# A change to a kernel

A Trainium2 kernel in raw Bass. Each change is traced through the code before it is run; then its result is given, and at the end why.

## The inputs

From the reference program:

~~~python
kernel_name = 'mk_gnn_preln_d4_gnn_r32_ae6f91'
~~~

The reference program's inputs, by name, type and shape:

~~~text
x: float32 [96, 1024]
src: int32 [1536]
dst: int32 [1536]
edge_type_5: int32 [1536]
edge_weight: float32 [1536]
L0_gnn_edge_type_weights: float32 [4]
L0_gnn_wq: float32 [1024, 1024]
L0_gnn_bq: float32 [1024]
L0_gnn_wk: float32 [1024, 1024]
L0_gnn_bk: float32 [1024]
L0_gnn_wv: float32 [1024, 1024]
L0_gnn_bv: float32 [1024]
L0_gnn_wiq: float32 [1024, 1024]
L0_gnn_biq: float32 [1024]
L0_gnn_wik: float32 [1024, 1024]
L0_gnn_bik: float32 [1024]
L0_gnn_wiv: float32 [1024, 1024]
L0_gnn_biv: float32 [1024]
L0_gnn_wo: float32 [1024, 1024]
L0_gnn_bo: float32 [1024]
L1_gnn_bias: float32 [1024]
L2_gnn_W: float32 [1024, 1024]
L2_gnn_b: float32 [1024]
L3_gnn_W1: float32 [1024, 256]
L3_gnn_b1: float32 [256]
L3_gnn_W2: float32 [256, 1024]
L3_gnn_b2: float32 [1024]
~~~

## The kernel

This version passes the check below.

~~~python
from contextlib import ExitStack
import concourse.bass as bass
from concourse import mybir
N = 96
D = 1024
H = 16
DH = D // H
MID = 256
E = 1536
P = 128
KT = D // P
EC = E // P
HALF = 512
ETYPES = 4
EPS = 1e-5
SCALE = DH ** -0.5
NEG = 1.0e30
TPC = 2
CW = TPC * D
LAYERS = ["q", "k", "v", "iq", "ik", "iv", "o", "W"]
CPL = KT // TPC
C_W1 = len(LAYERS) * CPL
C_W2 = C_W1 + 1
NCHUNK = C_W2 + 1
WHOLE = {0, 1, 2, 22}
SPLIT = [c for c in range(NCHUNK) if c not in WHOLE]
RAW_RING = 6
SPLIT_RING = 5
WARM_UP = 12
KEEP_BUSY = (8, 9, 9)
def gnn_kernel(nc, x, weights, bias_t, bias_rows, b1_row, edge_cols, edge_w, edge_rows, type_w, out):
    f32, f32r, bf16, i32 = (mybir.dt.float32, mybir.dt.float32r, mybir.dt.bfloat16, mybir.dt.int32)
    ALU = mybir.AluOpType
    ACT = mybir.ActivationFunctionType
    AX = mybir.AxisListType
    ctx = ExitStack()
    with ctx:
        def sb(name, shape, dt=f32):
            return ctx.enter_context(nc.sbuf_tensor(name, shape, dt))
        def sem(name):
            return ctx.enter_context(nc.semaphore(name))
        raw = sb("raw", [P, RAW_RING, CW])
        w_hi = sb("w_hi", [P, SPLIT_RING, CW], f32r)
        w_lo = sb("w_lo", [P, SPLIT_RING, CW], f32r)
        set_a, set_b, set_c = ((sb(f"{n}_hi", [P, KT, N], f32r), sb(f"{n}_lo", [P, KT, N], f32r))
                               for n in ("set_a", "set_b", "set_c"))
        parts_of = {"h": set_a, "v": set_a, "ag": set_a, "q": set_b, "attn": set_b, "ah3": set_b,
                    "k": set_c, "ah2": set_c}
        h_t = sb("h_t", [P, KT, N])
        z_t = sb("z_t", [P, KT, N])
        xa = sb("xa", [N, D])
        xb = sb("xb", [N, D])
        u = sb("u", [N, D])
        y_sb = sb("y_sb", [N, D])
        arena = sb("arena", [P, 4096])
        onehot = arena[:, :].bitcast(bf16)
        dst_oh = onehot[:, 0:2304].rearrange("p (c a n) -> p c a n", c=EC, a=2)
        src_oh = onehot[:, 2304:6912].rearrange("p (c a n) -> p c a n", c=EC, a=4)
        probs = arena[0:N, 0:1536].rearrange("p (h m) -> p h m", h=H)
        q2t = arena[:, 1536:2304].rearrange("p (k n) -> p k n", k=KT)
        k2t = arena[:, 2304:3072].rearrange("p (k n) -> p k n", k=KT)
        probs_t = arena[0:N, 1536:3072].rearrange("p (h m) -> p h m", h=H)
        v2 = arena[0:N, 3072:4096]
        b_l2 = arena[0:N, 0:D]
        b2_tile = arena[0:N, 3072:4096]
        bt = sb("bt", [P, 6, KT])
        b1 = sb("b1", [1, MID])
        ecol_i = sb("ecol_i", [P, 3, EC], i32)
        ecol = sb("ecol", [P, 3, EC])
        ew = sb("ew", [P, EC])
        ew_parts = sb("ew_parts", [P, 3, EC], bf16)
        ew_rest = sb("ew_rest", [P, 2, EC])
        erow_i = sb("erow_i", [2, E], i32)
        erow = y_sb[0:2, :].bitcast(bf16)[:, 0:E]
        coef = sb("coef", [2, P], bf16)
        cell = sb("cell", [P, EC])
        later = sb("later", [P, P], bf16)
        junk = z_t[:].rearrange("p k n -> p (k n)").bitcast(bf16)
        n_later = sb("n_later", [P, EC])
        digit = sb("digit", [P, EC])
        tw = sb("tw", [P, ETYPES])
        spa = sb("spa", [P, ETYPES])
        spb = sb("spb", [P, ETYPES])
        sp = sb("sp", [P, ETYPES])
        code = sb("code", [P, EC])
        vtmp = sb("vtmp", [P, EC])
        vtmp2 = sb("vtmp2", [P, EC])
        iota_i = sb("iota_i", [P, N], i32)
        iota = sb("iota", [P, N])
        ident = sb("ident", [P, P])
        ones = sb("ones", [P, N])
        eps_t = sb("eps_t", [P, 1])
        table = sb("table", [P, 1])
        stats = sb("stats", [N, 4, 4, 6])
        mv = sb("mv", [N, 4, 2])
        std = sb("std", [N, 4])
        rstd = sb("rstd", [N, 4])
        cnt = sb("cnt", [N, 2, N])
        deg = sb("deg", [N, 2])
        dsq = sb("dsq", [N, 2])
        dinv = sb("dinv", [N, 2])
        half_a = sb("half_a", [N, 2, N])
        a2t = sb("a2t", [N, N])
        a3t = sb("a3t", [N, N])
        a_s = sb("a_s", [N, N])
        a2_sum = sb("a2_sum", [N, 1])
        w96t = sb("w96t", [N, N])
        mask = sb("mask", [N, N])
        cls = sb("cls", [N, N])
        cls_i = sb("cls_i", [N, N], i32)
        mtmp = sb("mtmp", [N, N])
        nmx = sb("nmx", [N, H])
        sm = sb("sm", [N, H])
        rs = sb("rs", [N, H])
        u1t = sb("u1t", [N, N])
        hid = y_sb[:, 0:MID]
        ps = ctx.enter_context(nc.psum_tensor("ps", [P, 8, HALF], f32))
        def place(h):
            return 4 * (2 * (h // 8) + h % 2) + h % 8 // 2
        def y_ps(i):
            return ps[0:N, 2 * i:2 * i + 2, :]
        PARTS = [(0, MID, MID + HALF), (1, MID + HALF, D), (2, 0, MID)]
        SL = [slice(a, b) for _, a, b in PARTS]
        def part_ps(i):
            bank, a, b = PARTS[i]
            return ps[0:N, bank, 0:b - a]
        raw_in = [sem(f"raw_in{i}") for i in range(RAW_RING)]
        hi_done = sem("hi_done")
        lo_done = sem("lo_done")
        chunk_used = sem("chunk_used")
        consts = sem("consts")
        S = {}
        def ev(name):
            if name not in S:
                S[name] = sem(name)
            return S[name]
        y_slot = {"q": 0, "k": 1, "v": 0, "iq": 1, "ik": 0, "iv": 1}
        block = ctx.enter_context(nc.Block())
        def raw_slot(c):
            return c % RAW_RING
        def wait_raw(eng, c):
            eng.wait_ge(raw_in[raw_slot(c)], 16 * (c // RAW_RING + 1))
        def split_index(c):
            return SPLIT.index(c)
        def columns(tile):
            return slice(0, CW) if tile is None else slice(tile * D, (tile + 1) * D)
        tr_order = ["q", "k", "v", "iq", "ik"]
        bias_of = {"q": 0, "k": 1, "v": 2, "iq": 3, "ik": 4}
        NCONST = 5 + EC
        @block.sync
        def _(sp_):
            sp_.dma_start(xa[:], x).then_inc(ev("x_in"), 16)
            for c in range(NCHUNK):
                old = c - RAW_RING
                if old >= 0:
                    if old in WHOLE:
                        sp_.wait_ge(chunk_used, old + 1)
                    else:
                        sp_.wait_ge(lo_done, TPC * (split_index(old) + 1))
                sp_.dma_start(raw[:, raw_slot(c), :], weights[c]).then_inc(raw_in[raw_slot(c)], 16)
                if c == 23:
                    sp_.wait_ge(ev("tr_h"), 2)
                    sp_.dma_start(u[:], bias_rows[0:1, :].partition_broadcast(N)).then_inc(ev("bo_in"), 16)
                if c == 27:
                    sp_.wait_ge(ev("tr_ik"), 2)
                    sp_.dma_start(y_sb[:], bias_rows[1:2, :].partition_broadcast(N)).then_inc(ev("l1b_in"), 16)
                if c == 29:
                    sp_.wait_ge(ev("probs_tr"), 4)
                    sp_.dma_start(b_l2, bias_rows[2:3, :].partition_broadcast(N)).then_inc(ev("l2b_in"), 16)
                if c == 31:
                    sp_.wait_ge(ev("attn_mm"), 4)
                    sp_.dma_start(b2_tile, bias_rows[3:4, :].partition_broadcast(N)).then_inc(ev("b2_in"), 16)
            sp_.wait_ge(ev("result"), 2)
            sp_.dma_start(out[:, MID:D], xa[:, MID:D]).then_inc(ev("stored0"), 16)
            sp_.wait_ge(ev("stored0"), 16)
        @block.gpsimd
        def _(pool):
            pool.iota(iota_i[:], pattern=[[1, N]], base=0, channel_multiplier=0).then_inc(consts, 1)
            pool.memset(ident[:], 0.0).then_inc(consts, 1)
            pool.memset(later[:], 1.0).then_inc(consts, 1)
            pool.wait_ge(consts, 3)
            pool.affine_select(out=ident[:], in_=ident[:], compare_op=ALU.not_equal, fill=1.0, base=0,
                               pattern=[[-1, P]], channel_multiplier=1).then_inc(consts, 1)
            pool.affine_select(out=later[:], in_=later[:], compare_op=ALU.is_gt, fill=0.0, base=0,
                               pattern=[[1, P]], channel_multiplier=-1).then_inc(consts, 1)
            for c in range(EC):
                pool.memset(digit[:, c:c + 1], 16.0 ** c).then_inc(consts, 1)
            pool.wait_ge(ev("ecol_f"), 1)
            step = ev("code_step")
            steps = [0]
            def chained(ins):
                steps[0] += 1
                ins.then_inc(step, 1)
                pool.wait_ge(step, steps[0])
            for t in range(ETYPES + 1):
                k = (t - 1) % ETYPES
                dst = code if t == 0 else vtmp
                chained(pool.tensor_scalar(dst[:], ecol[:, 2, :], float(t), 2.0 ** k, ALU.is_equal, ALU.mult))
                if t:
                    chained(pool.tensor_tensor(code[:], code[:], vtmp[:], ALU.add))
            pool.wait_ge(consts, NCONST)
            chained(pool.tensor_tensor(code[:], code[:], digit[:], ALU.mult))
            pool.wait_ge(ev("ew_in"), 16)
            chained(pool.tensor_copy(ew_parts[:, 0, :], ew[:]))
            chained(pool.tensor_tensor(ew_rest[:, 0, :], ew[:], ew_parts[:, 0, :], ALU.subtract))
            chained(pool.tensor_copy(ew_parts[:, 1, :], ew_rest[:, 0, :]))
            chained(pool.tensor_tensor(ew_rest[:, 1, :], ew_rest[:, 0, :], ew_parts[:, 1, :], ALU.subtract))
            chained(pool.tensor_copy(ew_parts[:, 2, :], ew_rest[:, 1, :]))
            pool.wait_ge(ev("onehots"), 2)
            for i in range(3):
                pool.tensor_tensor(src_oh[:, :, 1 + i, :], src_oh[:, :, 0, :],
                                   ew_parts[:, i, :].unsqueeze(2).broadcast_to((P, EC, N)),
                                   ALU.mult).then_inc(ev("edge_rows"), 1)
            pool.wait_ge(ev("last"), 1)
            chained(pool.tensor_tensor(code[:], code[:], n_later[:], ALU.mult))
            pool.tensor_tensor(dst_oh[:, :, 1, :], dst_oh[:, :, 0, :],
                               code[:].unsqueeze(2).broadcast_to((P, EC, N)), ALU.mult).then_inc(ev("edge_rows"), 1)
            pool.wait_ge(ev("present"), 1)
            pool.wait_ge(ev("classes"), 1)
            chained(pool.tensor_copy(cls[:], cls_i[:]))
            chained(pool.tensor_scalar(mask[:], mask[:], 1.0, NEG, ALU.subtract, ALU.mult))
            pool.wait_ge(ev("softplus"), 1)
            for j in range(ETYPES):
                k = (j + 1) % ETYPES
                chained(pool.tensor_scalar(mtmp[:], cls[:], float(j), sp[0:N, k:k + 1], ALU.is_equal, ALU.mult))
                last = pool.tensor_tensor(mask[:], mask[:], mtmp[:], ALU.add)
                if j < ETYPES - 1:
                    chained(last)
            last.then_inc(ev("mask"), 1)
            for b in range(4):
                pool.wait_ge(ev("row_sum"), b + 1)
                pool.tensor_tensor(probs[:, 4 * b:4 * b + 4, :], probs[:, 4 * b:4 * b + 4, :],
                                   rs[:, 4 * b:4 * b + 4].unsqueeze(2).broadcast_to((N, 4, N)),
                                   ALU.mult).then_inc(ev("normalized"), 1)
            pool.wait_ge(ev("bo_in"), 16)
            pool.tensor_tensor(xa[:], xa[:], u[:], ALU.add).then_inc(ev("x_bo"), 1)
            pool.wait_ge(ev("l2b_in"), 16)
            pool.wait_ge(ev("a2_sum"), 1)
            pool.tensor_tensor(b_l2, b_l2, a2_sum[:].broadcast_to((N, D)), ALU.mult).then_inc(ev("l2b_rows"), 1)
            pool.wait_ge(ev("l1b_in"), 16)
            for i in range(2):
                pool.wait_ge(ev("stats1"), i + 1)
                pool.tensor_tensor(xa[:, SL[i]], xa[:, SL[i]], y_sb[:, SL[i]], ALU.add).then_inc(ev("x2_part"), 1)
            pool.wait_ge(ev("l2b_rows"), 1)
            pool.wait_ge(ev("x2"), 1)
            pool.tensor_tensor(xb[:], xa[:], b_l2, ALU.add).then_inc(ev("x2_b"), 1)
            pool.wait_ge(ev("b2_in"), 16)
            pool.wait_ge(ev("x3"), 1)
            pool.tensor_tensor(xa[:], xb[:], b2_tile, ALU.add).then_inc(ev("x3_b"), 1)
        @block.scalar
        def _(act):
            act.wait_ge(ev("eps"), 1)
            act.activation(table[:], eps_t[:], ACT.Sqrt).then_inc(ev("tables"), 1)
            act.dma_start(ecol_i[:], edge_cols).then_inc(ev("ecol_in"), 16)
            act.dma_start(erow_i[:], edge_rows).then_inc(ev("row_in"), 16)
            act.dma_start(tw[:], type_w).then_inc(ev("tw_in"), 16)
            act.dma_start(ew[:], edge_w).then_inc(ev("ew_in"), 16)
            act.dma_start(bt[:], bias_t).then_inc(ev("bt_in"), 16)
            act.dma_start(b1[:], b1_row).then_inc(ev("b1_in"), 16)
            def split(c, tile=None):
                if c in WHOLE:
                    return
                i = split_index(c)
                wait_raw(act, c)
                if i >= SPLIT_RING:
                    act.wait_ge(chunk_used, SPLIT[i - SPLIT_RING] + 1)
                s = columns(tile)
                act.activation(w_hi[:, i % SPLIT_RING, s], raw[:, raw_slot(c), s], ACT.Copy)\
                   .then_inc(hi_done, TPC if tile is None else 1)
            def evacuate(name):
                act.wait_ge(chunk_used, CPL * (LAYERS.index(name) + 1))
                i = tr_order.index(name)
                if i:
                    act.wait_ge(ev(f"tr_{tr_order[i - 1]}"), 2)
                for hf in range(2):
                    act.activation(y_sb[:, hf * HALF:(hf + 1) * HALF], y_ps(y_slot[name])[:, hf, :],
                                   ACT.Copy).then_inc(ev(f"y_{name}"), 1)
            def leading(name, src, per):
                for b in range(KT // per):
                    act.wait_ge(ev(f"{name}_t"), b + 1)
                    s = slice(per * b, per * b + per)
                    act.activation(parts_of[name][0][:, s, :], src[:, s, :], ACT.Copy).then_inc(ev(f"{name}_h"), 1)
            def leading_ps(name, tiles, per):
                for b in range(tiles // per):
                    act.wait_ge(ev(f"{name}_mm"), b + 1)
                    act.activation(parts_of[name][0][:, per * b:per * (b + 1), :],
                                   ps[:, 4 + b, 0:per * N].rearrange("p (k n) -> p k n", k=per),
                                   ACT.Copy).then_inc(ev(f"{name}_h"), 1)
            def root(i):
                act.wait_ge(ev(f"mv{i}"), 1)
                act.activation(std[:, i:i + 1], mv[:, i, 1:2], ACT.Sqrt, bias=eps_t[0:N, :]).then_inc(ev(f"std{i}"), 1)
            root(0)
            act.wait_ge(ev("row_in"), 16)
            act.activation(erow, erow_i[:], ACT.Copy).then_inc(ev("erow"), 1)
            act.wait_ge(ev("tr_h"), 2)
            act.wait_ge(ev("h_t"), 1)
            act.activation(h_t[:, 4:8, :], ps[:, 3, 0:4 * N].rearrange("p (k n) -> p k n", k=4),
                           ACT.Copy).then_inc(ev("h_t"), 1)
            leading("h", h_t, 4)
            act.wait_ge(ev("neg_abs"), 1)
            act.activation(spb[:], spa[:], ACT.Exp).then_inc(ev("sp_exp"), 1)
            act.wait_ge(ev("sp_exp"), 1)
            act.activation(sp[:], spb[:], ACT.Ln, bias=1.0).then_inc(ev("sp_ln"), 1)
            split(2)
            split(3)
            split(4)
            split(5)
            evacuate("q")
            split(6)
            split(7)
            leading("q", z_t, 4)
            split(8)
            split(9)
            evacuate("k")
            split(10)
            split(11)
            leading("k", z_t, 4)
            for c in range(12, 15):
                split(c)
            evacuate("v")
            split(15)
            act.wait_ge(ev("deg"), 2)
            act.activation(dsq[:], deg[:], ACT.Sqrt).then_inc(ev("dsq"), 1)
            act.wait_ge(chunk_used, 3 * CPL)
            leading("v", z_t, 4)
            for c in range(16, 19):
                split(c)
            evacuate("iq")
            for c in range(19, 21):
                split(c)
            split(21)
            evacuate("ik")
            act.wait_ge(ev("tables"), 1)
            act.activation(table[:], eps_t[:], ACT.Exp).then_inc(ev("tables"), 1)
            split(23)
            for b in range(4):
                if b == 2:
                    split(24)
                act.wait_ge(ev("row_max"), b + 1)
                for k in range(4):
                    h = 4 * b + k
                    last = act.activation(probs[:, h, :], probs[:, h, :], ACT.Exp, bias=nmx[:, h:h + 1], scale=-1.0,
                                          accum_out=sm[:, h:h + 1])
                last.then_inc(ev("exps"), 1)
            split(25, 0)
            for b in range(4):
                if b == 2:
                    split(25, 1)
                act.wait_ge(ev("probs_tr"), b + 1)
                act.activation(probs_t[:, 4 * b:4 * b + 4, :], ps[0:N, 4 + b, 0:4 * N].rearrange("p (h m) -> p h m", h=4),
                               ACT.Copy).then_inc(ev("probs_t"), 1)
            split(26, 0)
            leading("attn", z_t, 2)
            split(26, 1)
            split(27)
            split(28)
            act.wait_ge(ev("tables"), 2)
            act.activation(table[:], eps_t[:], ACT.Sqrt).then_inc(ev("tables"), 1)
            split(29)
            split(30)
            root(1)
            split(31)
            root(2)
            leading_ps("ah2", KT, 2)
            split(32)
            split(33)
            root(3)
            leading_ps("ah3", KT, 2)
            act.wait_ge(ev("hid_mm"), 1)
            for k in range(2):
                s = slice(k * P, (k + 1) * P)
                act.activation(hid[:, s], ps[0:N, 3, s], ACT.Relu).then_inc(ev("hid"), 1)
            leading_ps("ag", 2, 1)
            act.wait_ge(ev("result"), 3)
            act.dma_start(out[:, 0:MID], xa[:, 0:MID]).then_inc(ev("stored1"), 16)
            act.wait_ge(ev("stored1"), 16)
        @block.vector
        def _(dve):
            done = sem("dve_chain")
            chain = [0]
            def link(ins):
                chain[0] += 1
                ins.then_inc(done, 1)
                dve.wait_ge(done, chain[0])
            def split(c, tile=None):
                if c in WHOLE:
                    return
                i = split_index(c)
                dve.wait_ge(hi_done, TPC * i + (TPC if tile is None else tile + 1))
                s = columns(tile)
                dve.tensor_tensor(w_lo[:, i % SPLIT_RING, s], raw[:, raw_slot(c), s],
                                  w_hi[:, i % SPLIT_RING, s].bitcast(f32), ALU.subtract)\
                   .then_inc(lo_done, TPC if tile is None else 1)
            def add_bias(name, dst, banks):
                for b in range(2):
                    dve.wait_ge(ev(f"tr_{name}"), b + 1)
                    dve.tensor_tensor(dst[:, 4 * b:4 * b + 4, :],
                                      ps[:, banks[b], 0:4 * N].rearrange("p (k n) -> p k n", k=4),
                                      bt[:, bias_of[name], 4 * b:4 * b + 4].unsqueeze(2).broadcast_to((P, 4, N)),
                                      ALU.add).then_inc(ev(f"{name}_t"), 1)
            def rest(name, src, per, blocks):
                for b in blocks:
                    dve.wait_ge(ev(f"{name}_h"), b + 1)
                    s = slice(per * b, per * b + per)
                    hi, lo = parts_of[name]
                    dve.tensor_tensor(lo[:, s, :], src[:, s, :], hi[:, s, :].bitcast(f32),
                                      ALU.subtract).then_inc(ev(f"{name}_l"), 1)
            def rest_ps(name, tiles, per):
                for b in range(tiles // per):
                    s = slice(per * b, per * (b + 1))
                    hi, lo = parts_of[name]
                    dve.wait_ge(ev(f"{name}_h"), b + 1)
                    dve.tensor_tensor(lo[:, s, :], ps[:, 4 + b, 0:per * N].rearrange("p (k n) -> p k n", k=per),
                                      hi[:, s, :].bitcast(f32), ALU.subtract).then_inc(ev(f"{name}_l"), 1)
            def bn(i, seg, xt):
                return dve.bn_stats(stats[:, i, seg, :], xt)
            def aggregate(i, nseg):
                dve.bn_aggr(mv[:, i, :], stats[:, i, 0:nseg, :]).then_inc(ev(f"mv{i}"), 1)
            def reciprocal_std(i):
                dve.wait_ge(ev(f"std{i}"), 1)
                link(dve.reciprocal(rstd[:, i:i + 1], std[:, i:i + 1]))
            dve.memset(eps_t[:], EPS).then_inc(ev("eps"), 1)
            dve.memset(ones[:], 1.0).then_inc(ev("ones"), 1)
            link(dve.memset(coef[:], 1.0))
            dve.memset(coef[0:1, :], float(N)).then_inc(ev("coef"), 1)
            dve.wait_ge(ev("x_in"), 16)
            link(bn(0, 0, xa[:, 0:HALF]))
            link(bn(0, 1, xa[:, HALF:D]))
            aggregate(0, 2)
            dve.wait_ge(consts, 1)
            link(dve.tensor_copy(iota[:], iota_i[:]))
            dve.wait_ge(ev("mv0"), 1)
            for hf in range(2):
                s = slice(hf * HALF, (hf + 1) * HALF)
                if hf:
                    reciprocal_std(0)
                    dve.wait_ge(consts, 5)
                    dve.tensor_scalar(a_s[:], ident[0:N, 0:N], rstd[:, 0:1], None, ALU.mult).then_inc(ev("scale0"), 1)
                dve.tensor_scalar(u[:, s], xa[:, s], mv[:, 0, 0:1], 0.0, ALU.subtract, ALU.max).then_inc(ev("h0"), 1)
            dve.wait_ge(ev("ecol_in"), 16)
            dve.tensor_copy(ecol[:], ecol_i[:]).then_inc(ev("ecol_f"), 1)
            dve.wait_ge(ev("ecol_f"), 1)
            def one_hots(oh, k):
                dve.tensor_tensor(oh[:, :, 0, :], iota[:].unsqueeze(1).broadcast_to((P, EC, N)),
                                  ecol[:, k, :].unsqueeze(2).broadcast_to((P, EC, N)),
                                  ALU.is_equal).then_inc(ev("onehots"), 1)
            dve.wait_ge(ev("tr_h"), 1)
            dve.tensor_copy(h_t[:, 0:4, :], ps[:, 2, 0:4 * N].rearrange("p (k n) -> p k n", k=4)).then_inc(ev("h_t"), 1)
            one_hots(src_oh, 0)
            one_hots(dst_oh, 1)
            rest("h", h_t, 4, range(2))
            dve.wait_ge(ev("tw_in"), 16)
            link(dve.tensor_scalar(spa[:], tw[:], -1.0, None, ALU.mult))
            dve.tensor_tensor(spa[:], spa[:], tw[:], ALU.min).then_inc(ev("neg_abs"), 1)
            link(dve.tensor_scalar(vtmp2[:], ecol[:, 0, :], float(N), None, ALU.mult))
            link(dve.tensor_tensor(cell[:], vtmp2[:], ecol[:, 1, :], ALU.add))
            dve.wait_ge(ev("cells"), 1)
            dve.wait_ge(consts, NCONST)
            cells_ps = ps[:, 5:8, :].rearrange("p b n -> p (b n)")
            for c in range(EC):
                s = slice(P * c, P * c + P)
                dve.scalar_tensor_tensor(out=junk[:, s], in0=cells_ps[:, s], scalar=cell[:, c:c + 1], in1=later[:],
                                         op0=ALU.is_equal, op1=ALU.mult, accum_out=n_later[:, c:c + 1])\
                   .then_inc(ev("counted"), 1)
                if c == 5:
                    split(2)
            dve.wait_ge(ev("counted"), EC)
            dve.tensor_scalar(n_later[:], n_later[:], 0.0, None, ALU.is_equal).then_inc(ev("last"), 1)
            for c in range(3, 7):
                split(c)
            dve.wait_ge(ev("bt_in"), 16)
            add_bias("q", z_t, (4, 7))
            split(7)
            rest("q", z_t, 4, range(2))
            split(8)
            split(9)
            split(10)
            dve.wait_ge(ev("graph_mm"), 2)
            dve.tensor_tensor(cnt[:, 0, :], ps[0:N, 5, 0:N], ident[0:N, 0:N], ALU.add).then_inc(ev("cnt0"), 1)
            link(dve.scalar_tensor_tensor(out=cls[:], in0=ident[0:N, 0:N], scalar=0.5, in1=ps[0:N, 5, N:2 * N],
                                          op0=ALU.mult, op1=ALU.max))
            dve.tensor_scalar(mask[:], cls[:], 0.0, None, ALU.is_gt).then_inc(ev("present"), 1)
            dve.tensor_scalar(cls_i[:], cls[:].bitcast(i32), 23, 3, ALU.logical_shift_right, ALU.bitwise_and)\
               .then_inc(ev("classes"), 1)
            dve.tensor_copy(w96t[:], ps[0:N, 6, 0:N]).then_inc(ev("w96t"), 1)
            dve.wait_ge(ev("cnt0"), 1)
            dve.tensor_reduce(deg[:, 0:1], cnt[:, 0, :], AX.X, ALU.add).then_inc(ev("deg"), 1)
            add_bias("k", z_t, (4, 7))
            split(11)
            rest("k", z_t, 4, range(2))
            split(12)
            split(13)
            split(14)
            dve.wait_ge(ev("cnt_tr"), 1)
            link(dve.tensor_copy(cnt[:, 1, :], ps[0:N, 5, 2 * N:3 * N]))
            dve.tensor_reduce(deg[:, 1:2], cnt[:, 1, :], AX.X, ALU.add).then_inc(ev("deg"), 1)
            add_bias("v", z_t, (4, 7))
            split(15)
            rest("v", z_t, 4, range(2))
            dve.wait_ge(ev("dsq"), 1)
            link(dve.reciprocal(dinv[:], dsq[:]))
            for i in range(2):
                dve.tensor_scalar(half_a[:, i, :], cnt[:, i, :], dinv[:, i:i + 1], None,
                                  ALU.mult).then_inc(ev("half_a"), 1)
            dve.wait_ge(ev("sp_ln"), 1)
            link(dve.tensor_scalar(spa[:], tw[:], 0.0, None, ALU.max))
            dve.tensor_tensor(sp[:], sp[:], spa[:], ALU.add).then_inc(ev("softplus"), 1)
            for c in range(16, 19):
                split(c)
            add_bias("iq", q2t, (4, 5))
            split(19)
            dve.wait_ge(ev("half_tr"), 2)
            dve.tensor_scalar(a2t[:], ps[0:N, 7, 0:N], dinv[:, 0:1], None, ALU.mult).then_inc(ev("adjacency"), 1)
            dve.tensor_scalar(a3t[:], ps[0:N, 7, N:2 * N], dinv[:, 1:2], None, ALU.mult).then_inc(ev("adjacency"), 1)
            split(20)
            split(21)
            add_bias("ik", k2t, (6, 7))
            dve.wait_ge(ev("mask"), 1)
            def row_maximum(b):
                s = slice(4 * b, 4 * b + 4)
                dve.wait_ge(ev("scores"), b + 1)
                link(dve.scalar_tensor_tensor(out=probs[:, s, :],
                                              in0=ps[0:N, 4 + b, 0:4 * N].rearrange("p (h m) -> p h m", h=4),
                                              scalar=-SCALE, in1=mask[:].unsqueeze(1).broadcast_to((N, 4, N)),
                                              op0=ALU.mult, op1=ALU.subtract))
                dve.tensor_reduce(nmx[:, s], probs[:, s, :], AX.X, ALU.min).then_inc(ev("row_max"), 1)
            def reciprocal_sum(b):
                s = slice(4 * b, 4 * b + 4)
                dve.wait_ge(ev("exps"), b + 1)
                dve.reciprocal(rs[:, s], sm[:, s]).then_inc(ev("row_sum"), 1)
            row_maximum(0)
            row_maximum(1)
            split(23)
            reciprocal_sum(0)
            reciprocal_sum(1)
            row_maximum(2)
            row_maximum(3)
            split(24)
            reciprocal_sum(2)
            reciprocal_sum(3)
            dve.wait_ge(ev("iv_half"), 1)
            dve.tensor_copy(v2[:, 0:HALF], y_ps(y_slot["iv"])[:, 0, :]).then_inc(ev("v2a"), 1)
            split(25, 0)
            dve.wait_ge(ev("iv_half"), 2)
            dve.tensor_copy(v2[:, HALF:D], y_ps(y_slot["iv"])[:, 1, :]).then_inc(ev("v2b"), 1)
            split(25, 1)
            for b in range(4):
                s = slice(2 * b, 2 * b + 2)
                dve.wait_ge(ev("attn_mm"), b + 1)
                dve.tensor_tensor(z_t[:, s, :], ps[:, 4 + b, 0:2 * N].rearrange("p (k n) -> p k n", k=2),
                                  bt[:, 5, s].unsqueeze(2).broadcast_to((P, 2, N)), ALU.add).then_inc(ev("attn_t"), 1)
                if b:
                    rest("attn", z_t, 2, [b - 1])
            rest("attn", z_t, 2, [3])
            split(26, 0)
            split(26, 1)
            split(27)
            dve.wait_ge(ev("row_mm"), 1)
            dve.tensor_copy(a2_sum[:], ps[0:N, 3, 0:1]).then_inc(ev("a2_sum"), 1)
            split(28)
            dve.wait_ge(ev("x_bo"), 1)
            for i in range(3):
                dve.wait_ge(ev("o_part"), i + 1)
                link(dve.tensor_tensor(xa[:, SL[i]], part_ps(i), xa[:, SL[i]], ALU.add))
                bn(1, i, xa[:, SL[i]]).then_inc(ev("stats1"), 1)
            dve.wait_ge(ev("stats1"), 3)
            aggregate(1, 3)
            dve.wait_ge(ev("mv1"), 1)
            dve.tensor_scalar(u[:, 0:N], xa[:, 0:N], mv[:, 1, 0:1], 0.0, ALU.subtract, ALU.max).then_inc(ev("u1"), 1)
            dve.wait_ge(ev("u1"), 1)
            dve.wait_ge(ev("l1b_in"), 16)
            link(dve.tensor_tensor(xa[:, SL[2]], xa[:, SL[2]], y_sb[:, SL[2]], ALU.add))
            for i in range(2):
                dve.wait_ge(ev("x2_part"), i + 1)
                bn(2, i, xa[:, SL[i]])
                if i == 0:
                    dve.wait_ge(ev("tr_u1"), 1)
                    dve.tensor_copy(u1t[:], ps[0:N, 4, 0:N]).then_inc(ev("u1t"), 1)
            reciprocal_std(1)
            dve.wait_ge(ev("l1_mm"), 1)
            dve.scalar_tensor_tensor(out=xa[:, 0:N], in0=ps[0:N, 5, 0:N], scalar=rstd[:, 1:2], in1=xa[:, 0:N],
                                     op0=ALU.mult, op1=ALU.add).then_inc(ev("x2"), 1)
            dve.wait_ge(ev("x2"), 1)
            link(bn(2, 2, xa[:, SL[2]]))
            def norm_and_scale(i, xt, at, key):
                aggregate(i, 3)
                dve.wait_ge(ev(f"mv{i}"), 1)
                for hf in range(2):
                    s = slice(hf * HALF, (hf + 1) * HALF)
                    if hf:
                        reciprocal_std(i)
                        dve.tensor_scalar(a_s[:], at[:], rstd[:, i:i + 1], None, ALU.mult).then_inc(ev(f"as_{key}"), 1)
                    dve.tensor_scalar(u[:, s], xt[:, s], mv[:, i, 0:1], 0.0, ALU.subtract, ALU.max)\
                       .then_inc(ev(f"u_{key}"), 1)
            norm_and_scale(2, xa[:], a2t, "ah2")
            split(29, 0)
            rest_ps("ah2", KT, 2)
            split(29, 1)
            for c in range(30, 33):
                split(c)
            dve.wait_ge(ev("x2_b"), 1)
            for i in range(3):
                dve.wait_ge(ev("W_part"), i + 1)
                x3 = dve.tensor_tensor(xb[:, SL[i]], part_ps(i), xb[:, SL[i]], ALU.add)
                if i == 2:
                    x3.then_inc(ev("x3"), 1)
                    dve.wait_ge(ev("x3"), 1)
                else:
                    link(x3)
                link(bn(3, i, xb[:, SL[i]]))
            norm_and_scale(3, xb, a3t, "ah3")
            rest_ps("ah3", KT, 2)
            split(33)
            rest_ps("ag", 2, 1)
            dve.wait_ge(ev("x3_b"), 1)
            for i in range(3):
                dve.wait_ge(ev("W2_part"), i + 1)
                dve.tensor_tensor(xa[:, SL[i]], part_ps(i), xa[:, SL[i]], ALU.add).then_inc(ev("result"), 1)
        @block.tensor
        def _(pe):
            def mm(o, l, r, start, stop):
                return pe.matmul(o, l, r, start=start, stop=stop)
            whole_of = {"h": h_t, "v": z_t, "attn": z_t}
            def wait_split(c, tile):
                if c not in WHOLE:
                    pe.wait_ge(lo_done, TPC * split_index(c) + tile + 1)
            def operands(c, z):
                if c in WHOLE:
                    wait_raw(pe, c)
                    return [(whole_of[z], raw[:, raw_slot(c), :].rearrange("p (t n) -> p t n", t=TPC))]
                i = split_index(c)
                hi = w_hi[:, i % SPLIT_RING, :].rearrange("p (t n) -> p t n", t=TPC)
                lo = w_lo[:, i % SPLIT_RING, :].rearrange("p (t n) -> p t n", t=TPC)
                zh, zl = parts_of[z]
                return [(zh, hi), (zh, lo), (zl, hi)]
            def chunk(name, c, z, tiles=range(TPC)):
                pairs = operands(c, z)
                for t in tiles:
                    wait_split(c, t)
                    kt = TPC * (c % CPL) + t
                    for pi, (zp, w) in enumerate(pairs):
                        for hf in range(2):
                            last = mm(y_ps(y_slot[name])[:, hf, :], zp[:, kt, :], w[:, t, hf * HALF:(hf + 1) * HALF],
                                      kt == 0 and pi == 0, kt == KT - 1 and pi == len(pairs) - 1)
                if TPC - 1 in tiles:
                    last.then_inc(chunk_used, 1)
            def last_chunks(chunks, kt0, z, outs, part_done, first=False, between=None,
                            z_ready=None):
                pairs = [operands(c, z) for c in chunks]
                for oi, (acc, a, b) in enumerate(outs):
                    for ci, c in enumerate(chunks):
                        for t in range(TPC):
                            if oi == 0:
                                wait_split(c, t)
                                if z_ready:
                                    pe.wait_ge(z_ready, t + 1)
                            kt = kt0 + TPC * ci + t
                            for pi, (zp, w) in enumerate(pairs[ci]):
                                stop = c == chunks[-1] and t == TPC - 1 and pi == len(pairs[ci]) - 1
                                last = mm(acc, zp[:, kt, :], w[:, t, a:b], first and ci == 0 and t == 0 and pi == 0, stop)
                        if oi == len(outs) - 1 and c != chunks[-1]:
                            last.then_inc(chunk_used, 1)
                    last.then_inc(part_done, 1)
                    if oi == 0 and between:
                        between()
                pe.wait_ge(part_done, len(outs))
                pe.nop().then_inc(chunk_used, 1)
            def transposes(name, banks):
                for b in range(2):
                    pe.wait_ge(ev(f"y_{name}"), b + 1)
                    for k in range(4):
                        kt = 4 * b + k
                        last = pe.transpose(ps[:, banks[b], k * N:(k + 1) * N], y_sb[:, kt * P:(kt + 1) * P],
                                            ident[0:N, 0:N])
                    last.then_inc(ev(f"tr_{name}"), 1)
            def keep_busy(n):
                for _ in range(n):
                    mm(ps[:, 6, 0:P], ident[:], ident[:], True, True)
            pe.wait_ge(consts, 5)
            keep_busy(WARM_UP)
            pe.wait_ge(ev("scale0"), 1)
            for b in range(2):
                pe.wait_ge(ev("h0"), b + 1)
                for k in range(4):
                    kt = 4 * b + k
                    last = mm(ps[:, 2 + b, k * N:(k + 1) * N], u[:, kt * P:(kt + 1) * P], a_s[:], True, True)
                last.then_inc(ev("tr_h"), 1)
            pe.wait_ge(ev("h_t"), 1)
            chunk("q", 0, "h", (0,))
            pe.wait_ge(ev("coef"), 1)
            pe.wait_ge(ev("erow"), 1)
            for b in range(3):
                last = mm(ps[:, 5 + b, :], coef[:], erow[:, b * HALF:(b + 1) * HALF], True, True)
            last.then_inc(ev("cells"), 1)
            chunk("q", 0, "h", (1,))
            pe.wait_ge(ev("h_t"), 2)
            pe.wait_ge(ev("h_l"), 2)
            for c in range(1, 4):
                chunk("q", c, "h")
            chunk("k", 4, "h")
            transposes("q", (4, 7))
            for c in range(5, 8):
                chunk("k", c, "h")
            pe.wait_ge(ev("edge_rows"), 4)
            for c in range(EC):
                last = mm(ps[0:N, 5, 0:2 * N], src_oh[:, c, 0, :], dst_oh[:, c, :, :].rearrange("p a n -> p (a n)"),
                          c == 0, c == EC - 1)
            last.then_inc(ev("graph_mm"), 1)
            for c in range(EC):
                for i in range(3):
                    last = mm(ps[0:N, 6, 0:N], dst_oh[:, c, 0, :], src_oh[:, c, 1 + i, :],
                              c == 0 and i == 0, c == EC - 1 and i == 2)
            last.then_inc(ev("graph_mm"), 1)
            pe.wait_ge(ev("y_q"), 2)
            chunk("v", 8, "h")
            pe.wait_ge(ev("q_t"), 2)
            transposes("k", (4, 7))
            for c in range(9, 12):
                chunk("v", c, "h")
            pe.wait_ge(ev("q_l"), 2)
            pe.wait_ge(ev("y_k"), 2)
            chunk("iq", 12, "q")
            pe.wait_ge(ev("cnt0"), 1)
            pe.transpose(ps[0:N, 5, 2 * N:3 * N], cnt[:, 0, :], ident[0:N, 0:N]).then_inc(ev("cnt_tr"), 1)
            pe.wait_ge(ev("k_t"), 2)
            transposes("v", (4, 7))
            for c in range(13, 16):
                chunk("iq", c, "q")
            pe.wait_ge(ev("k_l"), 2)
            pe.wait_ge(ev("y_v"), 2)
            chunk("ik", 16, "k")
            pe.wait_ge(ev("v_t"), 2)
            pe.wait_ge(ev("deg"), 2)
            transposes("iq", (4, 5))
            chunk("ik", 17, "k")
            pe.wait_ge(ev("half_a"), 2)
            for i in range(2):
                pe.transpose(ps[0:N, 7, i * N:(i + 1) * N], half_a[:, i, :], ident[0:N, 0:N]).then_inc(ev("half_tr"), 1)
            for c in range(18, 20):
                chunk("ik", c, "k")
            pe.wait_ge(ev("v_l"), 2)
            pe.wait_ge(ev("y_iq"), 2)
            chunk("iv", 20, "v", (0,))
            pe.wait_ge(ev("w96t"), 1)
            pe.wait_ge(ev("adjacency"), 2)
            transposes("ik", (6, 7))
            chunk("iv", 20, "v", (1,))
            pe.wait_ge(ev("iq_t"), 2)
            pe.wait_ge(ev("ik_t"), 2)
            for pair in range(2):
                for k in range(4):
                    for odd in range(2):
                        kt = 4 * pair + k
                        r = slice(DH * odd, DH * odd + DH)
                        last = mm(ps[0:N, 4 + 2 * pair + odd, k * N:(k + 1) * N], q2t[r, kt, :], k2t[r, kt, :], True, True)
                        if k == 3:
                            last.then_inc(ev("scores"), 1)
            chunk("iv", 21, "v")
            def transpose_probs(banks):
                for b in banks:
                    pe.wait_ge(ev("normalized"), b + 1)
                    for k in range(4):
                        last = pe.transpose(ps[0:N, 4 + b, k * N:(k + 1) * N], probs[:, 4 * b + k, :], ident[0:N, 0:N])
                    last.then_inc(ev("probs_tr"), 1)
            last_chunks([22, 23], 4, "v", [(y_ps(1)[:, hf, :], hf * HALF, (hf + 1) * HALF) for hf in range(2)],
                        ev("iv_half"), between=lambda: transpose_probs(range(2)))
            transpose_probs(range(2, 4))
            for b in range(4):
                pe.wait_ge(ev("v2b" if b >= 2 else "v2a"), 1)
                pe.wait_ge(ev("probs_t"), 2 * (b // 2) + 2)
                for k in range(4):
                    h = 4 * b + k
                    r = slice(DH * (h % 2), DH * (h % 2) + DH)
                    c0 = (k // 2) * N
                    last = mm(ps[r, 4 + b, c0:c0 + N], v2[:, h * DH:(h + 1) * DH], probs_t[:, place(h), :], True, True)
                last.then_inc(ev("attn_mm"), 1)
            def residual_layer(c0, z, blocks, part_done):
                for ci in range(CPL - 2):
                    pe.wait_ge(blocks, ci + 1)
                    pairs = operands(c0 + ci, z)
                    for t in range(TPC):
                        wait_split(c0 + ci, t)
                        kt = TPC * ci + t
                        for pi, (zp, w) in enumerate(pairs):
                            for i, (_, a, b) in enumerate(PARTS):
                                last = mm(part_ps(i), zp[:, kt, :], w[:, t, a:b], kt == 0 and pi == 0, False)
                    last.then_inc(chunk_used, 1)
                pe.wait_ge(blocks, CPL)
                last_chunks([c0 + 2, c0 + 3], 4, z, [(part_ps(i), a, b) for i, (_, a, b) in enumerate(PARTS)], part_done)
            pe.wait_ge(ev("ones"), 1)
            mm(ps[0:N, 3, 0:1], a2t[:], ones[0:N, 0:1], True, True).then_inc(ev("row_mm"), 1)
            residual_layer(6 * CPL, "attn", ev("attn_l"), ev("o_part"))
            keep_busy(KEEP_BUSY[0])
            pe.wait_ge(ev("u1"), 1)
            pe.transpose(ps[0:N, 4, 0:N], u[:, 0:N], ident[0:N, 0:N]).then_inc(ev("tr_u1"), 1)
            pe.wait_ge(ev("u1t"), 1)
            mm(ps[0:N, 5, 0:N], u1t[:], w96t[:], True, True).then_inc(ev("l1_mm"), 1)
            keep_busy(KEEP_BUSY[1])
            def aggregation(key):
                pe.wait_ge(ev(f"as_{key}"), 1)
                for b in range(4):
                    pe.wait_ge(ev(f"u_{key}"), b // 2 + 1)
                    for k in range(2):
                        kt = 2 * b + k
                        last = mm(ps[:, 4 + b, k * N:(k + 1) * N], u[:, kt * P:(kt + 1) * P], a_s[:], True, True)
                    last.then_inc(ev(f"{key}_mm"), 1)
            aggregation("ah2")
            residual_layer(7 * CPL, "ah2", ev("ah2_l"), ev("W_part"))
            pe.wait_ge(ev("b1_in"), 16)
            mm(ps[0:N, 3, 0:MID], ones[0:1, :], b1[:], True, False)
            keep_busy(KEEP_BUSY[2])
            aggregation("ah3")
            i = split_index(C_W1)
            hi_z, lo_z = parts_of["ah3"]
            for kt in range(KT):
                if kt % 4 == 0:
                    wait_split(C_W1, kt // 4)
                if kt % 2 == 0:
                    pe.wait_ge(ev("ah3_l"), kt // 2 + 1)
                s = slice(kt * MID, (kt + 1) * MID)
                hi, lo = w_hi[:, i % SPLIT_RING, s], w_lo[:, i % SPLIT_RING, s]
                mm(ps[0:N, 3, 0:MID], hi_z[:, kt, :], hi, False, False)
                mm(ps[0:N, 3, 0:MID], hi_z[:, kt, :], lo, False, False)
                last = mm(ps[0:N, 3, 0:MID], lo_z[:, kt, :], hi, False, kt == KT - 1)
            last.then_inc(ev("hid_mm"), 1)
            for k in range(2):
                pe.wait_ge(ev("hid"), k + 1)
                mm(ps[:, 4 + k, 0:N], hid[:, k * P:(k + 1) * P], a3t[:], True, True).then_inc(ev("ag_mm"), 1)
            last_chunks([C_W2], 0, "ag", [(part_ps(i), a, b) for i, (_, a, b) in enumerate(PARTS)], ev("W2_part"),
                        first=True, z_ready=ev("ag_l"))
def kernel(**inputs):
    import numpy as np
    import concourse.bacc as bacc
    from concourse.bass_utils import run_bass_kernel_spmd
    a = {k: np.asarray(v) for k, v in inputs.items()}
    def chunks(w_kn):
        k, n = w_kn.shape
        return w_kn.reshape(k // (TPC * P), TPC, P, n).transpose(0, 2, 1, 3).reshape(-1, P, TPC * n)
    full = ["L0_gnn_wq", "L0_gnn_wk", "L0_gnn_wv", "L0_gnn_wiq", "L0_gnn_wik", "L0_gnn_wiv", "L0_gnn_wo", "L2_gnn_W"]
    w1 = a["L3_gnn_W1"].reshape(KT, P, MID).transpose(1, 0, 2).reshape(1, P, CW)
    weights = np.ascontiguousarray(np.concatenate([chunks(a[n].T) for n in full] + [w1, chunks(a["L3_gnn_W2"])]))
    cols = ["L0_gnn_bq", "L0_gnn_bk", "L0_gnn_bv", "L0_gnn_biq", "L0_gnn_bik", "L0_gnn_biv"]
    bias_t = np.ascontiguousarray(np.stack([a[n].reshape(KT, P).T for n in cols], axis=1))
    bias_rows = np.stack([a[n] for n in ("L0_gnn_bo", "L1_gnn_bias", "L2_gnn_b", "L3_gnn_b2")])
    edge_cols = np.ascontiguousarray(np.stack([a[n].reshape(EC, P).T for n in ("src", "dst", "edge_type_5")], axis=1))
    arrays = {
        "x": a["x"], "weights": weights, "bias_t": bias_t, "bias_rows": bias_rows, "b1_row": a["L3_gnn_b1"].reshape(1, MID), "edge_cols": edge_cols,
        "edge_w": np.ascontiguousarray(a["edge_weight"].reshape(EC, P).T),
        "edge_rows": np.ascontiguousarray(np.stack([a["src"], a["dst"]])),
        "type_w": np.ascontiguousarray(np.broadcast_to(a["L0_gnn_edge_type_weights"], (P, ETYPES))),
    }
    nc = bacc.Bacc("TRN2", target_bir_lowering=False, num_devices=1)
    aps = [nc.dram_tensor(n, v.shape, mybir.dt.from_np(v.dtype), kind="ExternalInput").ap() for n, v in arrays.items()]
    out = nc.dram_tensor("out", (N, D), mybir.dt.float32, kind="ExternalOutput").ap()
    gnn_kernel(nc, *aps, out)
    r = run_bass_kernel_spmd(nc, [arrays], core_ids=[0])
    return r.results[0]["out"]
~~~

## The check

Each version is built for the chip and then run in the instruction-level simulator with its race detector on. The run must end, and the outputs must be finite and agree with the reference within bounds. A version can fail by a data race, a semaphore race, a deadlock, NaN or inf, wrong values, a read of memory that it has not written, or a refusal by the build. The simulator fills memory that was never written with NaN and refuses most reads of bytes that still belong to an earlier tile.

## Change 1, to the kernel above

~~~diff
--- before.py
+++ after.py
@@ -255,8 +255,6 @@
             act.dma_start(erow_i[:], edge_rows).then_inc(ev("row_in"), 16)
             act.dma_start(tw[:], type_w).then_inc(ev("tw_in"), 16)
             act.dma_start(ew[:], edge_w).then_inc(ev("ew_in"), 16)
-            act.dma_start(bt[:], bias_t).then_inc(ev("bt_in"), 16)
-            act.dma_start(b1[:], b1_row).then_inc(ev("b1_in"), 16)
             def split(c, tile=None):
                 if c in WHOLE:
                     return
@@ -290,6 +288,8 @@
                 act.wait_ge(ev(f"mv{i}"), 1)
                 act.activation(std[:, i:i + 1], mv[:, i, 1:2], ACT.Sqrt, bias=eps_t[0:N, :]).then_inc(ev(f"std{i}"), 1)
             root(0)
+            act.dma_start(bt[:], bias_t).then_inc(ev("bt_in"), 16)
+            act.dma_start(b1[:], b1_row).then_inc(ev("b1_in"), 16)
             act.wait_ge(ev("row_in"), 16)
             act.activation(erow, erow_i[:], ACT.Copy).then_inc(ev("erow"), 1)
             act.wait_ge(ev("tr_h"), 2)
@@ -301,10 +301,9 @@
             act.activation(spb[:], spa[:], ACT.Exp).then_inc(ev("sp_exp"), 1)
             act.wait_ge(ev("sp_exp"), 1)
             act.activation(sp[:], spb[:], ACT.Ln, bias=1.0).then_inc(ev("sp_ln"), 1)
-            split(2)
-            split(3)
-            split(4)
-            split(5)
+            for c in range(3, 6):
+                for tile in range(TPC):
+                    split(c, tile)
             evacuate("q")
             split(6)
             split(7)
@@ -466,8 +465,10 @@
                     split(2)
             dve.wait_ge(ev("counted"), EC)
             dve.tensor_scalar(n_later[:], n_later[:], 0.0, None, ALU.is_equal).then_inc(ev("last"), 1)
-            for c in range(3, 7):
-                split(c)
+            for c in range(3, 6):
+                for tile in range(TPC):
+                    split(c, tile)
+            split(6)
             dve.wait_ge(ev("bt_in"), 16)
             add_bias("q", z_t, (4, 7))
             split(7)
~~~

### Trace

1. The hunks in the diff's order.
 - ACT, start: the `bt` and `b1` loads leave the initial run of DMA starts (semaphores `bt_in`, `b1_in`; SBUF `bt` [128, 6, 8], `b1` [1, 256]).
 - ACT, after `root(0)`: the same two loads reappear, before the wait on `row_in`.
 - ACT, after the `Ln`: `split(2)` goes. `split(3)`, `split(4)` and `split(5)` become six half-chunk calls (`raw`, `w_hi`, `hi_done`, `raw_in`).
 - DVE, after `last`: chunks 3, 4 and 5 become six half-chunk calls, followed by `split(6)` whole (`hi_done`, `lo_done`, `w_lo`).

2. The first hunk pair: can the loads' later place starve a reader? The readers of `bt` are the `add_bias` calls and the attention bias add, all on DVE. They come after `dve.wait_ge(ev("bt_in"), 16)`, which stands before `add_bias("q", ...)`. The reader of `b1` is PE, after `pe.wait_ge(ev("b1_in"), 16)`, just before `mm(ps[0:N, 3, 0:MID], ones[0:1, :], b1[:], True, False)`. Each semaphore has one DMA and so reaches 16 only when all of that transfer has landed; the Trainium skill's DMA page says only the full 16 means that. No read precedes its wait. There is no other writer of either buffer, so nothing has to be cleared before the DMA starts.

3. Does the move close a wait cycle? ACT now issues the loads after `act.wait_ge(ev("mv0"), 1)` and the Sqrt. `mv0` comes from DVE's `aggregate(0, 2)`, which needs `x_in` and DVE's own `link` chain. `x_in` comes from the first instruction on the sync queue. ACT reaches that wait after `eps`, DVE's first memset. DVE waits for `bt_in` far after `mv0`: between them it needs, besides its own increments, `std0`, `consts`, `ecol_in`, `tr_h`, `h_h`, `tw_in`, `cells`, `hi_done`. `ecol_in` and `tw_in` are still issued before `root(0)`. `std0` is `root(0)` itself, ahead of the loads. `cells` needs `erow` and `coef`; ACT gives `erow` and `h_h` after the loads are issued, and issuing a load waits for nothing. Every edge points forward, and no cycle forms.

4. What does removing `split(2)` take away on ACT? The function begins `if c in WHOLE: return`, and `WHOLE = {0, 1, 2, 22}`. The call emitted no instruction. DVE's surviving `if c == 5: split(2)` also returns at once, so no lone waiter is left behind. Chunk 2 is read by PE straight from `raw` under `wait_raw`.

5. The split indices. `SPLIT` is 3 to 21, then 23 to 33, so chunk 3 has index 0, chunk 4 index 1, chunk 5 index 2, chunk 6 index 3, and the ring slots are 0, 1, 2, 3. Since `SPLIT_RING` is 5, the test `if i >= SPLIT_RING` is false for all of these, and no `chunk_used` wait is repeated or missed. `wait_raw(act, 3)` waits for `raw_in[3] >= 16`, chunk 4 for `raw_in[4]`, chunk 5 for `raw_in[5]`; each is met twice, harmlessly, by the first load of that slot.

6. Do the ACT increments meet the DVE thresholds? `.then_inc(hi_done, TPC if tile is None else 1)` gives, over the six calls, 1, 2, 3, 4, 5, 6. Chunk 6, whole, takes it to 8. On DVE `dve.wait_ge(hi_done, TPC * i + (TPC if tile is None else tile + 1))` asks for 1 (chunk 3, tile 0), 2 (tile 1), 3, 4, 5, 6, then 8 for chunk 6. They match one for one. Later the count is unchanged: chunk 7, index 4, reaches 10 on both sides. All increments of `hi_done` come from ACT, which the skill describes as strict FIFO, so value 1 cannot come from any activation but the first half of chunk 3.

7. Do the halves cover the same bytes? `columns(0)` is 0:1024 and `columns(1)` is 1024:2048; together `CW = 2048`. While DVE subtracts columns 0:1024 of slot 0, ACT may write 1024:2048 of the same slot of `w_hi`. The column ranges are disjoint, and both engines only read `raw`. The operands keep dtype and partition start 0 on all sides; each is SBUF, f32 in and f32r out, and DVE views `w_hi` as f32 as before.

8. Can PE start on a chunk too early? `wait_split(c, tile)` waits for `lo_done >= TPC * split_index(c) + tile + 1`. For chunk 3 it waits for 1, then 2; DVE's half calls add 1 each, in FIFO order. At `lo_done` 1 PE runs the products of t = 0, which use `w[:, 0, ...]`, columns 0:1024 of slot 0 of `w_hi` and `w_lo`. Both are finished: DVE's subtraction of tile 0 waited for ACT's tile 0. Tile 1 may still be in writing, but its columns are touched only after the wait for 2. Chunk 5, index 2, waits for 5 and 6, which its two halves supply. Chunk 6 waits for 7 and 8 and gets both in one increment of 2.

9. Can the sync queue refill a `raw` slot early? For c = 9 the old chunk is 3 and the queue waits for `lo_done >= 2`: both halves subtracted, therefore both halves also copied by ACT. For c = 11 the old chunk is 5 and the wait is for 6. A half count, such as 1, does not pass the wait for 2. For c = 8 the old chunk is 2, in `WHOLE`, under `chunk_used >= 3`, untouched.

10. Do the extra instructions upset neighbours? Before the ACT halves stands the `Ln` that writes `sp`, after them `evacuate("q")`; neither touches `raw` or `w_hi`. On DVE the neighbour before is the in-place `n_later` test, the one after the whole split of chunk 6 in slot 3; no byte is shared. The loop names `c` and `tile` are locals of the engine functions and are passed as arguments. DVE's in-order progress still matches ACT's: ACT gives chunks 3 to 5 before `evacuate("q")`, which waits for `chunk_used >= 4`; PE needs chunk 3's `lo_done` of 2 for that, which DVE supplies without needing anything from ACT beyond `hi_done` 2. DVE then waits for `hi_done` 8 from `split(6)`, after the evacuation, as the order already had it: the evacuation also needs only `chunk_used` and PE's progress, and transposes come after. Nothing waits in a ring.

11. Weighing. No fault was found on any schedule. The riskiest new access is PE reading tile 0 of chunk 3 in `w_hi` and `w_lo` while tile 1 is still being written; it is closed by `pe.wait_ge(lo_done, TPC * split_index(c) + tile + 1)` together with the disjoint slices from `columns(tile)`. The forecast is that the version runs to its end with the same values.

Verdict before the run: it passes the check (chance of passing: 96 in 100).

### Result

The version passed the check.

## Why change 1 passed

A near version read memory that it had not written, or went out of bounds:

~~~text
RuntimeError: Attempt to read data for sbuf tensor w_hi (id: 7) accessed memory that's uninitialized
~~~

From that version to this one:

~~~diff
--- before.py
+++ after.py
@@ -23,5 +23,5 @@
 C_W2 = C_W1 + 1
 NCHUNK = C_W2 + 1
-WHOLE = {0, 1, 22}
+WHOLE = {0, 1, 2, 22}
 SPLIT = [c for c in range(NCHUNK) if c not in WHOLE]
 RAW_RING = 6
@@ -256,6 +256,4 @@
             act.dma_start(tw[:], type_w).then_inc(ev("tw_in"), 16)
             act.dma_start(ew[:], edge_w).then_inc(ev("ew_in"), 16)
-            act.dma_start(bt[:], bias_t).then_inc(ev("bt_in"), 16)
-            act.dma_start(b1[:], b1_row).then_inc(ev("b1_in"), 16)
             def split(c, tile=None):
                 if c in WHOLE:
@@ -291,4 +289,6 @@
                 act.activation(std[:, i:i + 1], mv[:, i, 1:2], ACT.Sqrt, bias=eps_t[0:N, :]).then_inc(ev(f"std{i}"), 1)
             root(0)
+            act.dma_start(bt[:], bias_t).then_inc(ev("bt_in"), 16)
+            act.dma_start(b1[:], b1_row).then_inc(ev("b1_in"), 16)
             act.wait_ge(ev("row_in"), 16)
             act.activation(erow, erow_i[:], ACT.Copy).then_inc(ev("erow"), 1)
~~~

The removal of `split(2)` on ACT could most easily have broken this, because DVE keeps its own `split(2)` under `if c == 5:`. It holds because `WHOLE = {0, 1, 2, 22}` makes `split` return at `if c in WHOLE:` on both engines. Chunk 2 then has no halves, and PE reads it from `raw` under `wait_raw`.

The near version shows what that set prevents. With `WHOLE = {0, 1, 22}`, chunk 2 has split index 0 and ring slot 0, and chunk 3 has index 1. DVE's `split(2)` waits for `hi_done` of 2. ACT no longer writes chunk 2, so the two halves of chunk 3 bring `hi_done` to 2 and let DVE through. DVE then reads slot 0 of `w_hi`, which nothing has written; chunk 3 went to slot 1. The message names `w_hi` as uninitialized but not the reading instruction; by the code DVE's `split(2)` is the first reader of `w_hi`, since PE reads it only after a `lo_done` that DVE's splits give. The deciding rule, that a count does not say which chunk was written, comes from the code; the refusal comes from the message.

Here chunk 3 is index 0, and the six half calls give 1 to 6 on both engines. The moved loads keep their own semaphores and waits.

The trace in hindsight. The forecast was right. Step 4 decided it: `split(2)` emits nothing on either engine, and step 6 matched the remaining counts, 1 to 6 and then 8 for chunk 6. Step 10 has one false clause: DVE supplies chunk 3's count "without needing anything from ACT beyond `hi_done` 2". Before those halves DVE also waits for ACT's `std0`, for `h_h` in `rest("h", ...)`, and for `cells`, which depends on ACT's `erow`. ACT issues all of these before its first half call, so the conclusion stands. The result settles the absence of a wait cycle from the moved loads and of a failure from the half-chunk counts in the simulator. Behaviour on a chip is not run.

To carry over. When a call is removed on one engine and its partner stays on another, check that the guard set silences both; otherwise a shared count can be met by the next item's increments and release a read of a slot nobody wrote.
